# A change to a kernel

A Trainium2 kernel in raw Bass. Each change is traced through the code before it is run; then its result is given, and at the end why.

## The inputs

From the reference program:

~~~python
kernel_name = 'mk_conv_attn_hybrid_d2_conv_nchw128_12ba79'
~~~

The reference program's inputs, by name, type and shape:

~~~text
x: float32 [4, 128, 64, 64]
L0_conv_norm_w: float32 [128]
L0_conv_norm_b: float32 [128]
L0_conv_Wq: float32 [128, 128]
L0_conv_bq: float32 [128]
L0_conv_Wk: float32 [128, 128]
L0_conv_bk: float32 [128]
L0_conv_Wv: float32 [128, 128]
L0_conv_bv: float32 [128]
L0_conv_Wo: float32 [128, 128]
L0_conv_bo: float32 [128]
L1_attn_Wq: float32 [128, 128]
L1_attn_bq: float32 [128]
L1_attn_Wk: float32 [128, 128]
L1_attn_bk: float32 [128]
L1_attn_Wv: float32 [128, 128]
L1_attn_bv: float32 [128]
L1_ffn_router_w: float32 [128, 8]
L1_ffn_router_b: float32 [8]
L1_ffn_expert_w: float32 [8, 128, 128]
L1_ffn_expert_b: float32 [8, 128]
~~~

## The kernel

This version passes the check below. Parts that the changes do not touch are left out, as marked.

~~~python
import concourse.bass as bass
from concourse import mybir
from contextlib import ExitStack
def conv_attn_hybrid_kernel(nc, x, norm_w, norm_b, wq, bq, wk, bk, wv, bv_rows, wo, bo,
                            l1_wqT, l1_bq, l1_wkvT, l1_bkv_rows, router_w, router_b_rows,
                            expert_w, expert_b9, c_ident, c_center, c_mean, c_group, c_sel, c_lower,
                            c_edges, out):
    fp32, bf16, fp16, i32 = mybir.dt.float32, mybir.dt.bfloat16, mybir.dt.float16, mybir.dt.int32
    ALU = mybir.AluOpType
    ACT = mybir.ActivationFunctionType
    AX = mybir.AxisListType
    B, C, N = x.shape
    P = 128
    T = 512
    NCH = N // T
    NALL = B * NCH
    KT = N // P
    KG = 1024
    NG = N // KG
    SLOTS = (T // P) * NG
    HQ = 256
# ... lines 22 to 29 left out
    E = router_w.shape[1]
# ... lines 31 to 46 left out
    with ctx:
# ... lines 48 to 66 left out
        rw_s = sb("rw_s", [P, E])
# ... lines 68 to 97 left out
        tt = sb("tt", [P, 2, T])
# ... lines 99 to 108 left out
        t1 = sb("t1", [P, 2, T])
        lg, ex, em, gt = (sb(n, [P, 4, E]) for n in ("lg", "ex", "em", "gt"))
# ... lines 111 to 114 left out
        gT = sb("gT", [P, T], bf16)
        zg = sb("zg", [P, 2, T])
        osb = zg[:, 1, :]
        ob = sb("ob", [P, T])
        waste = sb("waste", [P, T], bf16)
        above, equal = (y[:, i * 4 * E * E:(i + 1) * 4 * E * E].rearrange("p (a n) -> p a n", a=4) for i in range(2))
        psS = pb("psS", [P, 2, KG])
        psO = pb("psO", [P, T])
        ps0 = pb("ps0", [P, T])
        ps1 = pb("ps1", [P, T])
        ps2 = pb("ps2", [P, T])
# ... lines 126 to 135 left out
        scores_ready, max_taken, max_joined, parts_scaled, probs_made = (
# ... lines 137 to 140 left out
        pv_done, heads_copied, layer0_out = (sem(n) for n in ("pv_done", "heads_copied", "layer0_out"))
        tokens_turned, summed, mean_made, squared, rsqrt_step = (
# ... lines 143 to 146 left out
        l1_q_made, l1_q_stored, l1_kv_made, l1_kv_stored, edges_masked, block_summed, window_added = (
            sem(n) for n in ("l1_q_made", "l1_q_stored", "l1_kv_made", "l1_kv_stored", "edges_masked",
                             "block_summed", "window_added"))
        window_scaled, attended, t1_ready, logits_made, gate_step, exps_made = (
            sem(n) for n in ("window_scaled", "attended", "t1_ready", "logits_made", "gate_step", "exps_made"))
        compared, tie_step, tied, weighed, part_step, parted = (
            sem(n) for n in ("compared", "tie_step", "tied", "weighed", "part_step", "parted"))
        gates_turned, gates_stored, gate_spread, gated, expert_done, result_ready, stored = (
            sem(n) for n in ("gates_turned", "gates_stored", "gate_spread", "gated", "expert_done",
# ... lines 156 to 160 left out
        late += [(dst[:, :], src) for dst, src in (
            (lower, c_lower), (wq1_s, l1_wqT), (wkv1_s, l1_wkvT), (bkv1_s, l1_bkv_rows), (rw_s, router_w),
# ... lines 163 to 166 left out
        def first_slot(n):
            return LEAD + SLOTS * n
        def side_slot(n):
            return first_slot(n) + SIDE_START - SLOTS
        SCORE_AT = {first_slot(n) + i: (n, i) for n in range(NALL) for i in range(SLOTS)}
        KEY_AT = {first_slot(NCH * b) - KEY_LEAD + g: (b, g) for b in range(B) for g in range(NG)}
        QUERY_AT = {max(0, first_slot(n) - QUERY_LEAD): n for n in range(NALL)}
        QUERY_LOW_AT = {slot + 1: n for slot, n in QUERY_AT.items()}
        VALUE_AT = {first_slot(NCH * b) + VALUE_SLOT + 2 * g: (b, g) for b in range(B) for g in range(NG)}
        PV_AT = {first_slot(n) + PV_START + UNIT * u + s: (n, u, s)
                 for n in range(NALL) for u in range(2) for s in range(UNIT)}
        SIDE_AT = {side_slot(n) + j: (n, j) for n in range(1, NALL + 4) for j in range(SLOTS)}
# ... lines 179 to 185 stand in the diff
        NORM_AT = {first_slot(NCH * b - 1) + NORM_SLOT + t: (b, t) for b in range(1, B) for t in range(NCH)}
        TOTAL_AT = {slot: (SLOTS * n + i) // NG for slot, (n, i) in SCORE_AT.items() if i % NG == NG - 1}
        RING = [("group", 0)]
        for slot in range(END):
            if slot in SCORE_AT:
                RING.append(("scores", SLOTS * SCORE_AT[slot][0] + SCORE_AT[slot][1]))
# ... lines 192 to 197 left out
        TURN = {job: r for r, job in enumerate(RING)}
        def bank(kind, i):
# ... lines 200 to 207 stand in the diff
                if b:
                    sp.wait_ge(q_made, NCH * (b - 1) + t + 1)
                    sp.wait_ge(v_made, NG * (b - 1) + t // 2 + 1)
                tile = slice(t * T, (t + 1) * T)
                sp.dma_start(h[:, tile], x[bass.ds(b, 1), :, tile].rearrange("a c n -> (a c) n")).then_inc(x_loaded[t], 16)
            def load_residual(n):
                if n >= 2:
                    sp.wait_ge(t1_ready, n - 1)
                c = n % NCH
                sp.dma_start(tt[:, n % 2, :], x[bass.ds(n // NCH, 1), :, c * T:(c + 1) * T].rearrange("a c n -> (a c) n")
                             ).then_inc(residual_loaded, 16)
            def store(m):
                sp.wait_ge(result_ready, m + 1)
                c = m % NCH
                sp.dma_start(out[bass.ds(m // NCH, 1), :, c * T:(c + 1) * T].rearrange("a c n -> (a c) n"),
                             ob[:, :]).then_inc(stored, 16)
            def turn(n, i):
                u, g = i // UNIT, i % NG
                k = SLOTS * n + i
# ... lines 227 to 234 left out
            for dst, src in early:
                sp.dma_start(dst, src).then_inc(consts_loaded, 16)
            sp.wait_ge(setup_step, SETUP_STEPS)
            for slot in range(END):
                if slot - DELAY in SCORE_AT:
                    turn(*SCORE_AT[slot - DELAY])
# ... lines 241 to 249 stand in the diff
        def rsqrt_seed(eng, s, step, base, k):
            eng.tensor_scalar(s[1].bitcast(i32), s[0].bitcast(i32), 1, None, ALU.logical_shift_right).then_inc(step, 1)
            eng.wait_ge(step, base + k + 1)
            eng.tensor_scalar(s[3].bitcast(i32), s[1].bitcast(i32), -1.0, RSQRT_SEED, ALU.mult, ALU.add).then_inc(step, 1)
            eng.tensor_scalar(s[0], s[0], -0.5, None, ALU.mult).then_inc(step, 1)
            return k + 3
        def rsqrt_newton(eng, s, step, base, k, halves):
            for _ in range(3):
                eng.wait_ge(step, base + k)
                eng.tensor_tensor(s[1], s[3], s[3], ALU.mult).then_inc(step, 1)
                eng.wait_ge(step, base + k + 1)
                eng.tensor_tensor(s[2], s[1], s[0], ALU.mult).then_inc(step, 1)
                eng.wait_ge(step, base + k + 2)
                eng.tensor_tensor(s[1], s[2], halves, ALU.add).then_inc(step, 1)
                eng.wait_ge(step, base + k + 3)
                eng.tensor_tensor(s[3], s[3], s[1], ALU.mult).then_inc(step, 1)
# ... lines 266 to 268 left out
        def _(pool):
# ... lines 270 to 273 left out
            def residual(m):
                pool.wait_ge(heads_copied, m + 1)
                pool.wait_ge(residual_loaded, 16 * (m + 1))
                nc.gpsimd.tensor_tensor(tt[:, m % 2, :], osb, tt[:, m % 2, :], ALU.add).then_inc(layer0_out, 1)
            def join_sums(t):
                p = t % 2
                pool.wait_ge(parts_scaled, t + 1)
                pool.wait_ge(probs_made, NG * t + NG)
                nc.gpsimd.tensor_tensor(prod[:, p, :], rowsum[:, p, :], rescale[:, p, :], ALU.mult).then_inc(total_made, 1)
                pool.wait_ge(total_made, 3 * t + 1)
                nc.gpsimd.tensor_tensor(prod[:, p, 0:2], prod[:, p, 0:2], prod[:, p, 2:4], ALU.add).then_inc(total_made, 1)
                pool.wait_ge(total_made, 3 * t + 2)
                nc.gpsimd.tensor_tensor(total[:, p:p + 1], prod[:, p, 0:1], prod[:, p, 1:2], ALU.add).then_inc(total_made, 1)
            def part_weights(t):
                p = t % 2
                pool.wait_ge(inverse_made, t + 1)
                nc.gpsimd.tensor_scalar(weight[:, p, :], rescale[:, p, :], inverse[:, p:p + 1], PTOP, ALU.mult,
                                        ALU.mult).then_inc(weights_made, 1)
            def ln_mean(k, m):
                pool.wait_ge(summed[k], m + 1)
                nc.gpsimd.tensor_scalar(nmean[k][:, :], tsum[k][:, :], -1.0 / C, None, ALU.mult).then_inc(mean_made[k], 1)
            def ln_rsqrt(k, m):
                s = [rsm[k][:, i, :] for i in range(4)]
                assert rsqrt_newton(nc.gpsimd, s, rsqrt_step[k], RSQRT_STEPS * m, 4, halves[:, :]) == RSQRT_STEPS
                if k == 0:
                    pool.wait_ge(rsqrt_step[0], RSQRT_STEPS * (m + 1))
                    nc.gpsimd.tensor_tensor(noff[:, :], nmean[0][:, :], s[3], ALU.mult).then_inc(offset_made, 1)
            def mask_edges(m):
                pool.wait_ge(l1_kv_stored, 2 * m + 2)
                for s in (0, 1):
                    last = nc.gpsimd.tensor_tensor(v3[:, :, 2 * s, :], v3[:, :, 1, :],
                                                   edges[:, s, :].unsqueeze(2).to_broadcast([P, 4, P]), ALU.mult)
                last.then_inc(edges_masked, 1)
            def break_ties(m):
                pool.wait_ge(compared, m + 1)
                nc.gpsimd.tensor_tensor(equal[:, :, :], equal[:, :, :],
                                        lower[:, :].unsqueeze(1).to_broadcast([P, 4, E * E]), ALU.mult).then_inc(tie_step, 1)
                pool.wait_ge(tie_step, m + 1)
                nc.gpsimd.tensor_tensor(above[:, :, :], above[:, :, :], equal[:, :, :], ALU.add).then_inc(tied, 1)
            def gate_parts(m):
# ... lines 314 to 316 left out
                part = [gparts[:, :, :].rearrange("p a (r n) -> p a r n", n=GROW)[:, :, :, q * E:(q + 1) * E]
                        for q in range(GPARTS)]
                nc.gpsimd.tensor_tensor(gt4[:, :, GPARTS, :], gt4[:, :, 0, :],
                                        rsm[1][:, 3, :].unsqueeze(2).to_broadcast([P, 4, E]), ALU.mult).then_inc(part_step, 1)
# ... lines 321 to 323 left out
                nc.gpsimd.tensor_tensor(gr[:, :, :, :], gt4[:, :, :, :], part[0], ALU.subtract).then_inc(part_step, 1)
                pool.wait_ge(part_step, 4 * m + 3)
# ... lines 326 to 350 stand in the diff
                if slot - 1 in TOTAL_AT:
                    part_weights(TOTAL_AT[slot - 1])
# ... lines 353 to 359 stand in the diff
                act.dma_start(dst, src).then_inc(consts_loaded, 16)
            act.wait_ge(consts_loaded, CONSTS)
            act.wait_ge(consts_made, 4)
            nc.scalar.activation(sel[GROWS:GROWS + E * GPARTS, :, :].rearrange("p a n -> p (a n)"), self32, ACT.Copy).then_inc(consts_made, 1)
            nc.scalar.activation(identb[:, :], ident[:, :], ACT.Copy).then_inc(consts_made, 1)
# ... lines 365 to 370 left out
            def normalise(b, t):
                if t == 0:
                    act.wait_ge(prep_step, PREP_STEPS * b + PREP_STEPS)
                tile = h[:, t * T:(t + 1) * T]
                nc.scalar.activation(tile, tile, ACT.Identity, bias=gsm[:, 6:7], scale=gsm[:, 5:6]).then_inc(h_ready, 1)
            def key_high(b, g):
                i = NG * b + g
                act.wait_ge(k_made, i + 1)
                nc.scalar.activation(kh[:, g * KG:(g + 1) * KG], bank("keys", i), ACT.Identity, bias=bk_c).then_inc(k_high, 1)
            def query_high(n):
                act.wait_ge(q_made, n + 1)
                nc.scalar.activation(qh[:, n % 2, :], ps1[:, :], ACT.Identity, bias=bq_c).then_inc(q_high, 1)
            def value_high(b, g):
                i = NG * b + g
                act.wait_ge(v_made, i + 1)
                nc.scalar.activation(vh[:, 8 * g:8 * g + 8, :], bank("values", i).rearrange("p (a n) -> p a n", a=8),
                                     ACT.Copy).then_inc(v_high, 1)
            def part_scales(n, i):
                t = (SLOTS * n + i) // NG
                act.wait_ge(max_joined, t + 1)
                nc.scalar.activation(rescale[:, t % 2, :], nb[:, t % 2, :], ACT.Exp, scale=-1.0,
                                     bias=nbm[:, t % 2:t % 2 + 1]).then_inc(parts_scaled, 1)
            def exponentiate(n, i):
# ... lines 394 to 398 left out
                nc.scalar.activation(probs[:, k % RP, :], bank("scores", k), ACT.Exp, scale=sc[:, :],
                                     bias=nb[:, t % 2, g:g + 1],
# ... lines 401 to 410 left out
            def copy_heads(n):
                act.wait_ge(pv_done, 2 * UNIT * (n + 1))
                if n >= 4:
                    act.wait_ge(expert_done, E * (n - 3))
                nc.scalar.activation(osb, psO[:, :], ACT.Identity, scale=vsc[:, :], bias=bo_c).then_inc(heads_copied, 1)
            def ln_sums(k, m):
                act.wait_ge(tokens_turned[k], m + 1)
                if m and k == 0:
                    act.wait_ge(scaled, m)
                if m and k == 1:
                    act.wait_ge(squared[1], m)
                for u in range(4):
                    part = slice(u * P, (u + 1) * P)
                    last = nc.scalar.activation(xt[k][:, part], ps0[:, part], ACT.Copy, accum_out=tsum[k][:, u:u + 1])
                last.then_inc(summed[k], 1)
            def ln_squares(k, m, dst):
                act.wait_ge(mean_made[k], m + 1)
                if k == 1 and m:
                    act.wait_ge(squared[1], m)
                    act.wait_ge(rsqrt_step[1], RSQRT_STEPS * (m - 1) + 1)
                for u in range(4):
                    part = slice(u * P, (u + 1) * P)
                    last = nc.scalar.activation(dst[:, part], xt[k][:, part], ACT.Square, bias=nmean[k][:, u:u + 1],
                                                accum_out=tsq[k][:, u:u + 1])
                last.then_inc(squared[k], 1)
            def ln_scale(m):
                act.wait_ge(offset_made, m + 1)
                for u in range(4):
                    part = slice(u * P, (u + 1) * P)
                    last = nc.scalar.activation(y[:, part], xt[0][:, part], ACT.Identity, scale=rsm[0][:, 3, u:u + 1],
                                                bias=noff[:, u:u + 1])
                last.then_inc(scaled, 1)
            def ln_store(m):
                act.wait_ge(norm_turned, m + 1)
                nc.scalar.activation(y[:, :], ps0[:, :], ACT.Copy).then_inc(normed, 1)
# ... lines 446 to 453 stand in the diff
                else:
                    for part in (0, 1):
                        last = nc.scalar.activation(mcur[:, part, :], mst[:, ring_slot(m, 1 + part), :], ACT.Copy,
                                                    scale=float(C) ** -0.5)
                last.then_inc(window_scaled, 1)
            def exp_logits(m):
                act.wait_ge(gate_step, GATE_STEPS * m + 4)
                nc.scalar.activation(ex[:, :, :], em[:, :, :], ACT.Exp).then_inc(exps_made, 1)
            def store_centred(i):
                act.wait_ge(centred, i + 1)
                dst = ew_s[:, 4 * i:4 * i + 4, :].rearrange("p a n -> p (a n)") if i < 2 else rw_s[:, :]
# ... lines 465 to 495 stand in the diff
                if slot - DELAY in SCORE_AT:
                    split_high(*SCORE_AT[slot - DELAY])
# ... lines 498 to 509 left out
                    store_centred(CENTRE_AT[slot])
                if slot in HEADS_AT:
                    copy_heads(HEADS_AT[slot])
# ... lines 513 to 519 stand in the diff
            def setup():
                k = 0
                def link(ins):
                    nonlocal k
                    ins.then_inc(setup_step, 1)
                    k += 1
                    dve.wait_ge(setup_step, k)
                dve.wait_ge(wv_turned, 1)
                link(v.tensor_copy(wv_t, ps0[:, 0:P]))
                link(v.tensor_copy(bv_c, ps1[:, 0:1]))
                dve.wait_ge(wvo_made, 1)
                link(v.tensor_copy(wvo_s[:, :], ps0[:, P:2 * P]))
                link(v.tensor_tensor(bo_c, bo_c, ps1[:, 1:2], ALU.add))
                dve.wait_ge(abs_made, 1)
                link(v.scalar_tensor_tensor(most, cabs[:, 0:1], XHAT_MAX, cabs[:, 1:2], ALU.mult, ALU.add))
# ... lines 535 to 562 left out
                def link(ins):
                    ins.then_inc(prep_step, 1)
                    link.k += 1
                    dve.wait_ge(prep_step, PREP_STEPS * b + link.k)
# ... lines 567 to 630 left out
            def ln_seed(k, m):
                dve.wait_ge(squared[k], m + 1)
                if k == 1 and m:
                    dve.wait_ge(parted, m)
                s = [rsm[k][:, i, :] for i in range(4)]
                v.tensor_scalar(s[0], tsq[k][:, :], 1.0 / C, LN_EPS, ALU.mult, ALU.add).then_inc(rsqrt_step[k], 1)
                dve.wait_ge(rsqrt_step[k], RSQRT_STEPS * m + 1)
                rsqrt_seed(v, s, rsqrt_step[k], RSQRT_STEPS * m, 1)
            def l1_keys_values(m, i):
                dve.wait_ge(l1_kv_made, 2 * m + i + 1)
                kv = ps0[:, :].rearrange("p (a n) -> p a n", a=2)
                v.tensor_tensor(k3[:, 2 * i:2 * i + 2, :], kv[:, :, 0:P],
                                bkv1_s[:, 0:P].unsqueeze(1).to_broadcast([P, 2, P]), ALU.add)
                v.tensor_tensor(v3[:, 2 * i:2 * i + 2, 1, :], kv[:, :, P:2 * P],
                                bkv1_s[:, P:2 * P].unsqueeze(1).to_broadcast([P, 2, P]), ALU.add).then_inc(l1_kv_stored, 1)
            def add_windows(m, i):
# ... lines 647 to 649 left out
                if m or i:
                    dve.wait_ge(window_added, 2 * m + i)
                if m % NCH == 0 and i == 0:
                    for part in (1, 2):
                        last = v.tensor_copy(mst[:, ring_slot(m, i + part), :], ps0[:, part * P:(part + 1) * P])
                    last.then_inc(window_added, 1)
                    return
                first = ring_slot(m, i)
                if first + 1 < WR:
                    have = mst[:, first:first + 2, :].rearrange("p a n -> p (a n)")
                    v.tensor_tensor(have, ps0[:, 0:2 * P], have, ALU.add)
                else:
                    for part in (0, 1):
                        have = mst[:, ring_slot(m, i + part), :]
                        v.tensor_tensor(have, ps0[:, part * P:(part + 1) * P], have, ALU.add)
# ... lines 665 to 671 stand in the diff
                    link.k += 1
                    dve.wait_ge(gate_step, GATE_STEPS * m + link.k)
                link.k = k0
                return link
            def gate_logits(m):
# ... lines 677 to 683 stand in the diff
                link(v.tensor_reduce(lm[:, :].unsqueeze(2), lg[:, :, :], AX.X, ALU.max))
                v.tensor_tensor(em[:, :, :], lg[:, :, :], lm[:, :].unsqueeze(2).to_broadcast([P, 4, E]),
                                ALU.subtract).then_inc(gate_step, 1)
            def gate_compare(m):
                dve.wait_ge(l1_q_made, min(m + 3, NALL))
                grid = [P, 4, E, E]
                other, own = lg[:, :, :].unsqueeze(2).to_broadcast(grid), lg[:, :, :].unsqueeze(3).to_broadcast(grid)
                v.tensor_tensor(above[:, :, :].rearrange("p a (e n) -> p a e n", e=E), other, own, ALU.is_gt)
                v.tensor_tensor(equal[:, :, :].rearrange("p a (e n) -> p a e n", e=E), other, own,
                                ALU.is_equal).then_inc(compared, 1)
            def gate_weights(m):
                dve.wait_ge(tied, m + 1)
                link = gate_chain(m, 4)
                link(v.tensor_reduce(rank[:, :, :].rearrange("p a n -> p (a n)").unsqueeze(2),
                                     above[:, :, :].rearrange("p a (e n) -> p (a e) n", e=E), AX.X, ALU.add))
                dve.wait_ge(exps_made, m + 1)
                link(v.scalar_tensor_tensor(gt[:, :, :], rank[:, :, :], 1.5, ex[:, :, :], ALU.is_lt, ALU.mult))
                link(v.tensor_reduce(es[:, :].unsqueeze(2), gt[:, :, :], AX.X, ALU.add))
                link(v.reciprocal(er[:, :], es[:, :]))
                thrice = [P, 4, GPARTS, E]
                v.tensor_tensor(gt4[:, :, 0:GPARTS, :], gt[:, :, :].unsqueeze(2).to_broadcast(thrice),
                                er[:, :].unsqueeze(2).unsqueeze(3).to_broadcast(thrice), ALU.mult).then_inc(weighed, 1)
                assert link.k == GATE_STEPS, link.k
            def gate_input(m, e):
                dve.wait_ge(gate_spread, E * m + e + 1)
                if e == 1:
# ... lines 710 to 745 stand in the diff
            dve.wait_ge(consts_loaded, CONSTS)
            dve.wait_ge(consts_made, 6)
# ... lines 748 to 750 left out
            for slot in range(END):
# ... lines 752 to 765 left out
                if slot in GROUP_AT:
                    copy_group_statistics(GROUP_AT[slot])
# ... lines 768 to 774 stand in the diff
        def _(pe):
            mm = nc.tensor.matmul
            pe.wait_ge(consts_loaded, CONSTS)
            pe.wait_ge(consts_made, 6)
            mm(ps1[:, 0:1], bv_s, ident[:, 0:1], start=True, stop=True)
            nc.tensor.transpose(ps0[:, 0:P], wv_s, ident[:, :]).then_inc(wv_turned, 1)
            pe.wait_ge(setup_step, 2)
            mm(ps1[:, 1:2], wo_s, bv_c, start=True, stop=True)
            mm(ps0[:, P:2 * P], wv_t, wo_s, start=True, stop=True).then_inc(wvo_made, 1)
            pe.wait_ge(abs_made, 4)
            pe.wait_ge(setup_step, 5)
            for i in range(3):
                last = mm(ps0[:, i:i + 1], wabs[:, i, :], most, start=True, stop=True)
            last.then_inc(bounds_made, 1)
            pe.wait_ge(setup_step, 7)
            mm(ps0[0:3, 0:P], bound, ident[:, :], start=True, stop=True).then_inc(bounds_turned, 1)
            pe.wait_ge(setup_step, 9)
            mm(ps0[:, 0:3], ones[0:3, :], amd, start=True, stop=True).then_inc(bounds_shared, 1)
            pe.wait_ge(setup_step, SETUP_STEPS)
            def bank_free(kind, i):
# ... lines 795 to 798 left out
                if before == "scores":
                    pe.wait_ge(probs_made, k + 1)
# ... lines 801 to 806 left out
            def group_statistics(b):
                bank_free("group", b)
                pe.wait_ge(prep_step, PREP_STEPS * b + NCH + 2)
                mm(bank("group", b)[:, 0:2], group[:, :], chst[:, :], start=True, stop=True).then_inc(group_summed, 1)
            def project_keys(b, g):
# ... lines 812 to 814 left out
                for u in range(2):
                    last = mm(bank("keys", i)[:, u * T:(u + 1) * T], wk_s[:, :], h[:, g * KG + u * T:g * KG + (u + 1) * T],
# ... lines 817 to 824 left out
            def project_values(b, g):
                i = NG * b + g
                bank_free("values", i)
                for u in range(8):
                    at = g * KG + u * P
                    last = mm(bank("values", i)[:, u * P:(u + 1) * P], h[:, at:at + P], wvo_s[:, :], start=True, stop=True)
                last.then_inc(v_made, 1)
            def scores(n, i):
# ... lines 833 to 839 left out
                dst = bank("scores", k)
                query = slice(i // NG * P, (i // NG + 1) * P)
                for q, key, first, final in ((qh, kh, True, False), (qh, kl, False, False), (ql, kh, False, True)):
                    for half in range(KG // T):
                        at = g * KG + half * T
                        last = mm(dst[:, half * T:(half + 1) * T], q[:, n % 2, query], key[:, at:at + T],
                                  start=first, stop=final)
                last.then_inc(scores_ready, 1)
            def values(n, u, s):
# ... lines 849 to 857 left out
                dst = psO[:, u * HQ:(u + 1) * HQ]
                for w in range(4):
# ... lines 860 to 863 left out
                    last = mm(dst, vl[:, kt, :], high, start=False, stop=(kt == KT - 1))
                last.then_inc(pv_done, 1)
            def turn_tokens(k, m, src, ready):
                pe.wait_ge(ready, m + 1)
                if k == 0 and m >= 2:
                    pe.wait_ge(summed[1], m - 1)
                for u in range(4):
                    last = nc.tensor.transpose(ps0[:, u * P:(u + 1) * P], src[:, u * P:(u + 1) * P], ident[:, :])
                last.then_inc(tokens_turned[k], 1)
            def turn_norm(m):
                pe.wait_ge(scaled, m + 1)
                for u in range(4):
                    last = nc.tensor.transpose(ps0[:, u * P:(u + 1) * P], y[:, u * P:(u + 1) * P], ident[:, :])
                last.then_inc(norm_turned, 1)
            def l1_queries(m):
                pe.wait_ge(l1_kv_stored, 2 * m + 2)
                mm(ps0[:, :], wq1_s[:, :], y[:, :], start=True, stop=True).then_inc(l1_q_made, 1)
            def l1_keys_values(m, i):
                pe.wait_ge(normed, m + 1)
                if i:
                    pe.wait_ge(l1_kv_stored, 2 * m + 1)
                for u in range(2):
                    last = mm(ps0[:, 2 * u * P:2 * (u + 1) * P], y[:, (2 * i + u) * P:(2 * i + u + 1) * P],
                              wkv1_s[:, :], start=True, stop=True)
                last.then_inc(l1_kv_made, 1)
            def l1_block(m, i):
                pe.wait_ge(edges_masked, m + 1)
                pe.wait_ge(l1_q_stored, m + 1)
                if i:
                    pe.wait_ge(window_added, 2 * m + 1)
                for u in range(2):
                    last = mm(ps0[:, 0:3 * P], k3[:, 2 * i + u, :],
                              v3[:, 2 * i + u, :, :].rearrange("p a n -> p (a n)"), start=(u == 0), stop=(u == 1))
# ... lines 897 to 902 stand in the diff
                              start=True, stop=True)
                last.then_inc(attended, 1)
# ... lines 905 to 914 stand in the diff
                    pe.wait_ge(centred_stored, i)
                src = ew_s[:, 4 * i:4 * i + 4, :].rearrange("p a n -> p (a n)") if i < 2 else rw_s[:, :]
# ... lines 917 to 966 stand in the diff
                    scores(*SCORE_AT[slot])
                if slot in KEY_AT:
# ... lines 969 to 975 left out
                if slot in CENTRE_AT:
                    centre(CENTRE_AT[slot])
# ... lines 978 to 984 stand in the diff
    from concourse.bass_utils import run_bass_kernel_spmd
    def arr(name):
        return np.ascontiguousarray(inputs[name])
# ... lines 988 to 1033 left out
~~~

## The check

Each version is built for the chip and then run in the instruction-level simulator with its race detector on. The run must end, and the outputs must be finite and agree with the reference within bounds. A version can fail by a data race, a semaphore race, a deadlock, NaN or inf, wrong values, a read of memory that it has not written, or a refusal by the build. The simulator fills memory that was never written with NaN and refuses most reads of bytes that still belong to an earlier tile.

## Change 1, to the kernel above

~~~diff
--- before.py
+++ after.py
@@ -179,7 +179,28 @@
         CENTRE_AT = {first_slot(0) + 8 + 2 * i: i for i in range(3)}
         HEADS_AT = {first_slot(n) + PV_START + 2 * UNIT - 1: n for n in range(NALL)}
         RESIDUAL_AT = {first_slot(n) + SIDE_START - 2: n for n in range(NALL)}
-        END = side_slot(NALL + 3) + 11
+        STEPS = {"residual": (1, 0), "turn0": (1, 1), "squares0": (1, 2), "norm0": (1, 3), "scale0": (1, 5), "back0": (1, 6),
+                 "pair0": (1, 7), "pair1": (1, 8), "queries": (1, 9), "block0": (1, 10), "block1": (1, 11),
+                 "sums": (2, 12), "attend": (2, 13), "turn1": (2, 15), "sums1": (3, 0), "squares1": (3, 3), "norm1": (3, 5),
+                 "router": (3, 9), "logits": (3, 10), "compare": (3, 11), "weights": (3, 12), "parts": (3, 13),
+                 "gates": (3, 15), "store_gates": (3, 15), "bias": (4, 0), "result": (4, 9), "store": (4, 10)}
+        STEPS.update({f"spread{e}": (4, e) for e in range(E)})
+        STEPS.update({f"expert{e}": (4, e + 1) for e in range(E)})
+        LAST = NALL - 1
+        CLOSER = {LAST - 1: {"router": (3, 6), "logits": (3, 7), "compare": (3, 8), "weights": (3, 9), "parts": (3, 9),
+                             "gates": (3, 10), "store_gates": (3, 10)},
+                  LAST: {"sums": (2, 0), "attend": (2, 1), "turn1": (2, 2), "sums1": (2, 4), "squares1": (2, 6),
+                         "norm1": (2, 11), "router": (2, 11), "logits": (2, 12), "compare": (2, 13), "weights": (2, 14),
+                         "parts": (2, 14), "gates": (2, 15), "store_gates": (3, 8), "bias": (3, 10), "result": (4, 2),
+                         "store": (4, 3)}}
+        CLOSER[LAST].update({f"spread{e}": (3 + (9 + e) // SLOTS, (9 + e) % SLOTS) for e in range(E)})
+        CLOSER[LAST].update({f"expert{e}": (3 + (10 + e) // SLOTS, (10 + e) % SLOTS) for e in range(E)})
+        DUE = {}
+        for m in range(NALL):
+            for step in STEPS:
+                lag, j = CLOSER.get(m, {}).get(step, STEPS[step])
+                DUE.setdefault((m + lag, j), {})[step] = m
+        END = side_slot(NALL + 3) + 4
         LOAD_AT = {first_slot(NCH * (b - 1) + t) + (-4 if t else 8): (b, t) for b in range(1, B) for t in range(NCH)}
         STAT_AT = {first_slot(NCH * (b - 1) + t) + (STAT_SLOT if t else 12): (b, t) for b in range(1, B) for t in range(NCH)}
         GROUP_AT = {first_slot(NCH * b - 1) + GROUP_SLOT: b for b in range(1, B)}
@@ -200,8 +221,10 @@
             return psS[:, TURN[kind, i] % 2, :]
         def ring_slot(m, i):
             return ((NB + 2) * (m // NCH) + 2 * (m % NCH) + i) % WR
-        def has(n, lag):
-            return lag <= n < NALL + lag
+        def t1_of(m):
+            return t1[:, m % 2, :] if m < LAST else h[:, 0:T]
+        def gate_bank(m):
+            return ps2 if m < LAST - 1 else psS[:, 0, 0:T]
         @block.sync
         def _(sp):
             def load_x(b, t):
@@ -241,9 +264,9 @@
                 if slot in LOAD_AT:
                     load_x(*LOAD_AT[slot])
                 if slot in SIDE_AT:
-                    n, j = SIDE_AT[slot]
-                    if j == 10 and has(n, 4):
-                        store(n - 4)
+                    due = DUE.get(SIDE_AT[slot], {})
+                    if "store" in due:
+                        store(due["store"])
                 if slot in RESIDUAL_AT:
                     load_residual(RESIDUAL_AT[slot])
             sp.wait_ge(stored, 16 * NALL)
@@ -326,25 +349,23 @@
                 nc.gpsimd.tensor_copy(part[1], gr[:, :, :, :]).then_inc(part_step, 1)
                 pool.wait_ge(part_step, 4 * m + 4)
                 nc.gpsimd.tensor_tensor(part[2], gr[:, :, :, :], part[1], ALU.subtract).then_inc(parted, 1)
-            def side(n, j):
-                if has(n, 1):
-                    if j == 0:
-                        residual(n - 1)
-                    if j == 1:
-                        ln_mean(0, n - 1)
-                    if j == 3:
-                        ln_rsqrt(0, n - 1)
-                    if j == 9:
-                        mask_edges(n - 1)
-                if has(n, 3):
-                    if j == 0:
-                        ln_mean(1, n - 3)
-                    if j == 5:
-                        ln_rsqrt(1, n - 3)
-                    if j == 11:
-                        break_ties(n - 3)
-                    if j == 13:
-                        gate_parts(n - 3)
+            def side(due):
+                if "residual" in due:
+                    residual(due["residual"])
+                if "turn0" in due:
+                    ln_mean(0, due["turn0"])
+                if "norm0" in due:
+                    ln_rsqrt(0, due["norm0"])
+                if "queries" in due:
+                    mask_edges(due["queries"])
+                if "sums1" in due:
+                    ln_mean(1, due["sums1"])
+                if "norm1" in due:
+                    ln_rsqrt(1, due["norm1"])
+                if "compare" in due:
+                    break_ties(due["compare"])
+                if "parts" in due:
+                    gate_parts(due["parts"])
             pool.wait_ge(consts_loaded, CONSTS)
             pool.wait_ge(consts_made, 6)
             for slot in range(END):
@@ -353,7 +374,7 @@
                 if slot in TOTAL_AT:
                     join_sums(TOTAL_AT[slot])
                 if slot in SIDE_AT:
-                    side(*SIDE_AT[slot])
+                    side(DUE.get(SIDE_AT[slot], {}))
         @block.scalar
         def _(act):
             for dst, src in late:
@@ -446,8 +467,10 @@
             def l1_query(m):
                 act.wait_ge(l1_q_made, m + 1)
                 nc.scalar.activation(q1[:, m % 2, :], ps0[:, :], ACT.Identity, bias=bq1_c).then_inc(l1_q_stored, 1)
-            def scale_window(m, tiles_added):
-                act.wait_ge(window_added, 2 * tiles_added)
+            def scale_window(m):
+                act.wait_ge(window_added, 2 * min(m + 2, NALL))
+                if m == LAST:
+                    act.wait_ge(attended, m)
                 first = ring_slot(m, 1)
                 if first + 1 < WR:
                     last = nc.scalar.activation(mcur[:, :, :], mst[:, first:first + 2, :], ACT.Copy, scale=float(C) ** -0.5)
@@ -465,31 +488,30 @@
                 nc.scalar.activation(dst, ps2[:, 0:dst.shape[1]], ACT.Copy).then_inc(centred_stored, 1)
             def store_gates(m):
                 act.wait_ge(gates_turned, m + 1)
-                nc.scalar.activation(gT[:, :], ps2[:, 0:T // 2].bitcast(bf16), ACT.Copy).then_inc(gates_stored, 1)
-            def side(n, j):
-                if has(n, 1):
-                    if j == 1:
-                        ln_sums(0, n - 1)
-                    if j == 2:
-                        ln_squares(0, n - 1, y)
-                    if j == 5:
-                        ln_scale(n - 1)
-                    if j == 6:
-                        ln_store(n - 1)
-                    if j == 9:
-                        l1_query(n - 1)
-                if has(n, 2):
-                    if j == 12:
-                        scale_window(n - 2, min(n, NALL))
-                if has(n, 3):
-                    if j == 0:
-                        ln_sums(1, n - 3)
-                    if j == 3:
-                        ln_squares(1, n - 3, waste)
-                    if j == 10:
-                        exp_logits(n - 3)
-                    if j == 15:
-                        store_gates(n - 3)
+                if m >= LAST - 1:
+                    act.wait_ge(gate_spread, E * m)
+                nc.scalar.activation(gT[:, :], gate_bank(m)[:, 0:T // 2].bitcast(bf16), ACT.Copy).then_inc(gates_stored, 1)
+            def side(due):
+                if "turn0" in due:
+                    ln_sums(0, due["turn0"])
+                if "squares0" in due:
+                    ln_squares(0, due["squares0"], y)
+                if "scale0" in due:
+                    ln_scale(due["scale0"])
+                if "back0" in due:
+                    ln_store(due["back0"])
+                if "queries" in due:
+                    l1_query(due["queries"])
+                if "sums" in due:
+                    scale_window(due["sums"])
+                if "sums1" in due:
+                    ln_sums(1, due["sums1"])
+                if "squares1" in due:
+                    ln_squares(1, due["squares1"], waste)
+                if "logits" in due:
+                    exp_logits(due["logits"])
+                if "store_gates" in due:
+                    store_gates(due["store_gates"])
             for t in range(NCH):
                 normalise(0, t)
             for slot in range(END):
@@ -513,7 +535,7 @@
                 if slot in NORM_AT:
                     normalise(*NORM_AT[slot])
                 if slot in SIDE_AT:
-                    side(*SIDE_AT[slot])
+                    side(DUE.get(SIDE_AT[slot], {}))
         @block.vector
         def _(dve):
             v = nc.vector
@@ -665,7 +687,7 @@
                 v.tensor_copy(mst[:, ring_slot(m, i + 2), :], ps0[:, 2 * P:3 * P]).then_inc(window_added, 1)
             def l1_residual(m):
                 dve.wait_ge(attended, m + 1)
-                v.tensor_tensor(t1[:, m % 2, :], ps0[:, :], tt[:, m % 2, :], ALU.add).then_inc(t1_ready, 1)
+                v.tensor_tensor(t1_of(m), ps0[:, :], tt[:, m % 2, :], ALU.add).then_inc(t1_ready, 1)
             def gate_chain(m, k0):
                 def link(ins):
                     ins.then_inc(gate_step, 1)
@@ -677,7 +699,7 @@
                 dve.wait_ge(logits_made, m + 1)
                 link = gate_chain(m, 0)
                 dve.wait_ge(rsqrt_step[1], RSQRT_STEPS * (m + 1))
-                link(v.tensor_tensor(lg[:, :, :], ps2[:, 0:4 * E].rearrange("p (a n) -> p a n", a=4),
+                link(v.tensor_tensor(lg[:, :, :], gate_bank(m)[:, 0:4 * E].rearrange("p (a n) -> p a n", a=4),
                                      rsm[1][:, 3, :].unsqueeze(2).to_broadcast([P, 4, E]), ALU.mult))
                 link(v.tensor_tensor(lg[:, :, :], lg[:, :, :],
                                      rb_s[:, :].unsqueeze(1).to_broadcast([P, 4, E]), ALU.add))
@@ -710,36 +732,38 @@
                     dve.wait_ge(layer0_out, min(m + 4, NALL))
                 if e >= 2:
                     dve.wait_ge(expert_done, E * m + e - 1)
-                v.tensor_tensor(zg[:, e % 2, :], ps2[:, :], t1[:, m % 2, :], ALU.mult).then_inc(gated, 1)
+                v.tensor_tensor(zg[:, e % 2, :], ps2[:, :], t1_of(m), ALU.mult).then_inc(gated, 1)
             def result(m):
                 dve.wait_ge(expert_done, E * m + E)
                 if m:
                     dve.wait_ge(stored, 16 * m)
-                v.tensor_tensor(ob[:, :], ps1[:, :], t1[:, m % 2, :], ALU.add).then_inc(result_ready, 1)
-            def side(n, j):
-                if has(n, 4):
-                    if j < E:
-                        gate_input(n - 4, j)
-                    if j == 9:
-                        result(n - 4)
-                if has(n, 1):
-                    if j == 3:
-                        ln_seed(0, n - 1)
-                    if j in (7, 8):
-                        l1_keys_values(n - 1, j - 7)
-                    if j in (10, 11):
-                        add_windows(n - 1, j - 10)
-                if has(n, 3):
-                    if j == 5:
-                        ln_seed(1, n - 3)
-                    if j == 10:
-                        gate_logits(n - 3)
-                    if j == 11:
-                        gate_compare(n - 3)
-                    if j == 12:
-                        gate_weights(n - 3)
-                if has(n, 2) and j == 13:
-                    l1_residual(n - 2)
+                v.tensor_tensor(ob[:, :], ps1[:, :], t1_of(m), ALU.add).then_inc(result_ready, 1)
+            def side(due):
+                for e in range(E):
+                    if f"spread{e}" in due:
+                        gate_input(due[f"spread{e}"], e)
+                if "result" in due:
+                    result(due["result"])
+                if "norm0" in due:
+                    ln_seed(0, due["norm0"])
+                if "pair0" in due:
+                    l1_keys_values(due["pair0"], 0)
+                if "pair1" in due:
+                    l1_keys_values(due["pair1"], 1)
+                if "block0" in due:
+                    add_windows(due["block0"], 0)
+                if "block1" in due:
+                    add_windows(due["block1"], 1)
+                if "norm1" in due:
+                    ln_seed(1, due["norm1"])
+                if "logits" in due:
+                    gate_logits(due["logits"])
+                if "compare" in due:
+                    gate_compare(due["compare"])
+                if "weights" in due:
+                    gate_weights(due["weights"])
+                if "attend" in due:
+                    l1_residual(due["attend"])
             for t in range(NCH):
                 tile_statistics(0, t)
             channel_statistics(0)
@@ -768,7 +792,7 @@
                 if slot - 1 in GROUP_AT:
                     group_norm(GROUP_AT[slot - 1])
                 if slot in SIDE_AT:
-                    side(*SIDE_AT[slot])
+                    side(DUE.get(SIDE_AT[slot], {}))
                 if slot in QUERY_LOW_AT:
                     query_low(QUERY_LOW_AT[slot])
         @block.tensor
@@ -897,6 +921,8 @@
                 last.then_inc(block_summed, 1)
             def l1_attend(m):
                 pe.wait_ge(window_scaled, m + 1)
+                if m:
+                    pe.wait_ge(summed[1], m)
                 pe.wait_ge(l1_q_stored, m + 1)
                 for i in range(2):
                     last = mm(ps0[:, 2 * i * P:2 * (i + 1) * P], mcur[:, i, :], q1[:, m % 2, 2 * i * P:2 * (i + 1) * P],
@@ -905,10 +931,13 @@
             def router(m):
                 pe.wait_ge(t1_ready, m + 1)
                 pe.wait_ge(centred_stored, 3)
-                if m:
+                if m >= LAST - 1:
+                    pe.wait_ge(probs_made, SLOTS * NALL)
+                    pe.wait_ge(gates_stored, m)
+                elif m:
                     pe.wait_ge(gated, E * m)
                 for u in range(4):
-                    last = mm(ps2[:, u * E:(u + 1) * E], t1[:, m % 2, u * P:(u + 1) * P], rw_s[:, :], start=True, stop=True)
+                    last = mm(gate_bank(m)[:, u * E:(u + 1) * E], t1_of(m)[:, u * P:(u + 1) * P], rw_s[:, :], start=True, stop=True)
                 last.then_inc(logits_made, 1)
             def centre(i):
                 if i:
@@ -917,50 +946,56 @@
                 mm(ps2[:, 0:src.shape[1]], y[:, 0:P], src, start=True, stop=True).then_inc(centred, 1)
             def turn_gates(m):
                 pe.wait_ge(parted, m + 1)
-                dst = ps2[:, 0:T // 2].bitcast(bf16)
+                dst = gate_bank(m)[:, 0:T // 2].bitcast(bf16)
                 for u in range(4):
                     last = nc.tensor.transpose(dst[:, u * P:(u + 1) * P], gparts[:, u, :], identb[:, :])
                 last.then_inc(gates_turned, 1)
             def expert_bias(m):
                 pe.wait_ge(gates_stored, m + 1)
                 pe.wait_ge(q_low, min(m + 6, NALL))
+                if m == LAST:
+                    pe.wait_ge(result_ready, m)
                 mm(ps1[:, :], eb_s[:, :], gT[:, :], start=True, stop=False)
             def spread_gate(m, e):
-                if e:
+                if m or e:
                     pe.wait_ge(gated, E * m + e)
+                pe.wait_ge(gates_stored, m + 1)
                 mm(ps2[:, :], sel[:, e, :], gT[:, :], start=True, stop=True).then_inc(gate_spread, 1)
             def expert(m, e):
                 pe.wait_ge(gated, E * m + e + 1)
                 mm(ps1[:, :], ew_s[:, e, :], zg[:, e % 2, :], start=False, stop=(e == E - 1)).then_inc(expert_done, 1)
-            def side(n, j):
-                if has(n, 4):
-                    if j == 0:
-                        expert_bias(n - 4)
-                    if j < E:
-                        spread_gate(n - 4, j)
-                    if 1 <= j <= E:
-                        expert(n - 4, j - 1)
-                if has(n, 3):
-                    if j == 9:
-                        router(n - 3)
-                    if j == 15:
-                        turn_gates(n - 3)
-                if has(n, 1):
-                    if j == 1:
-                        turn_tokens(0, n - 1, tt[:, (n - 1) % 2, :], layer0_out)
-                    if j == 6:
-                        turn_norm(n - 1)
-                    if j in (7, 8):
-                        l1_keys_values(n - 1, j - 7)
-                    if j == 9:
-                        l1_queries(n - 1)
-                    if j in (10, 11):
-                        l1_block(n - 1, j - 10)
-                if has(n, 2):
-                    if j == 13:
-                        l1_attend(n - 2)
-                    if j == 15:
-                        turn_tokens(1, n - 2, t1[:, n % 2, :], t1_ready)
+            def side(due):
+                if "bias" in due:
+                    expert_bias(due["bias"])
+                for e in range(E):
+                    if f"spread{e}" in due:
+                        spread_gate(due[f"spread{e}"], e)
+                    if e and f"expert{e - 1}" in due:
+                        expert(due[f"expert{e - 1}"], e - 1)
+                if f"expert{E - 1}" in due:
+                    expert(due[f"expert{E - 1}"], E - 1)
+                if "router" in due:
+                    router(due["router"])
+                if "gates" in due:
+                    turn_gates(due["gates"])
+                if "turn0" in due:
+                    turn_tokens(0, due["turn0"], tt[:, due["turn0"] % 2, :], layer0_out)
+                if "back0" in due:
+                    turn_norm(due["back0"])
+                if "pair0" in due:
+                    l1_keys_values(due["pair0"], 0)
+                if "pair1" in due:
+                    l1_keys_values(due["pair1"], 1)
+                if "queries" in due:
+                    l1_queries(due["queries"])
+                if "block0" in due:
+                    l1_block(due["block0"], 0)
+                if "block1" in due:
+                    l1_block(due["block1"], 1)
+                if "attend" in due:
+                    l1_attend(due["attend"])
+                if "turn1" in due:
+                    turn_tokens(1, due["turn1"], t1_of(due["turn1"]), t1_ready)
             group_statistics(0)
             for slot in range(END):
                 if slot in SCORE_AT:
@@ -978,7 +1013,7 @@
                 if slot in PV_AT:
                     values(*PV_AT[slot])
                 if slot in SIDE_AT:
-                    side(*SIDE_AT[slot])
+                    side(DUE.get(SIDE_AT[slot], {}))
 def kernel(**inputs):
     import numpy as np
     import concourse.bacc as bacc
~~~

### Trace

1. The diff in order.
 - Tables: STEPS, CLOSER, DUE; END shrinks by 7.
 - `t1_of`: the last chunk's t1 moves to `h[:, 0:T]`. `gate_bank`: the last two chunks' logits and turned gates move from ps2 to psS bank 0.
 - SP: store through DUE. Pool: side through DUE.
 - ACT: `scale_window` waits `attended`; `store_gates` waits `gate_spread`; side through DUE.
 - DVE: reads and writes use `t1_of` and `gate_bank`; side through DUE.
 - PE: `l1_attend` waits `summed[1]`; the router's wait splits; `expert_bias` waits `result_ready`; `spread_gate` waits `gated` and `gates_stored`; side through DUE.

2. Constants. `above` and `equal` need 2·4·E·E = T = 512 columns of y, so E = 8. The steps reach j = 15, so SLOTS = 16. Write L = LAST = NALL−1.

3. Does DUE reproduce the old schedule for m < L−1? Old "j == 12 has(n,2)" is sums (2,12), attend is (2,13), turn1 is (2,15), router (3,9), gates (3,15), spread e (4,e), expert e (4,e+1), result (4,9), store (4,10). All match. `min(m + 2, NALL)` equals the old `min(n, NALL)`. The order inside one slot also matches: DVE does gate inputs, result, then chunk n−1, n−3, n−2; PE does bias, spread j, expert j−1, router, gates and the rest.

4. Can one DUE cell hold a step for two chunks, losing one? At n = L+2, chunk L−1 has sums1 0, squares1 3, norm1 5, router 6, logits 7, compare 8, weights 9, gates 10. Chunk L has sums1 4, squares1 6, norm1 11, router 11, logits 12, compare 13, weights 14, gates 15. At n = L+3, spreads of L−1 take j 0..7 and experts 1..8; chunk L's spread0 is at 9 and expert0 at 10. Nothing collides.

5. Does END cut work? Chunk L: spread7 and expert6 at (L+4, 0), expert7 at 1, result 2, store 3. L+4 = NALL+3, and END = side_slot(NALL+3)+4 includes j = 3. `stored` reaches 16·NALL.

6. psS bank 0 (psS row 0, columns 0..511, one 2 KiB bank). Is it free? Side n = NALL+1 starts after every score is issued. `pe.wait_ge(probs_made, SLOTS * NALL)` waits for the last exponential, which follows the maxima. For m = L, `gates_stored >= L` means ACT has copied L−1's gates out, and DVE's logits read precedes that through `parted`. `turn_gates` waits `parted`, so it cannot cross the logits read. The bf16 view of 256 fp32 columns matches the ps2 form. No bank conflict.

7. ps2 around the split. Router L−1 no longer waits `gated`, but it does not write ps2. Spread(L−1, 0) waits `gated >= 8(L−1)`, spread(L, 0) waits `gated >= 8L`. Gates turned in ps2 for earlier chunks are covered by `gates_stored >= m+1`. Closed.

8. `h[:, 0:T]` as t1. Are projections still reading it? DVE writes it after `attended >= L+1`. PE issued all key, value and query projections earlier, and the Trainium skill's TensorE page states that matmuls complete in program order. The ACT normalisation precedes those projections. h receives x by plain HWDGE DMA and is an fp32-path operand like t1. The old slot t1[L%2] is still needed by chunk L−2's result at (L+2, 9), while chunk L's attend is at (L+2, 1); the new buffer separates these.

9. ps0 and mcur in the tail. ACT at (L+2, 0) runs scale_window(L) before ln_sums(1, L−1). Could it overwrite mcur under attend(L−1)? `act.wait_ge(attended, m)` with m = L closes that; attend(L−1) sits on PE at (L+1, 13). PE's attend(L) at j 1 writes ps0: `summed[1] >= L` waits for ACT's reads of turn1(L−1). turn1(L) then waits `t1_ready >= L+1`, after DVE's ps0 read.

10. Second layer norm buffers. ln_sums(1, L) at j 4 waits `squared[1] >= L`, made at j 3. Squares at j 6 wait `rsqrt_step[1] >= STEPS·(L−1)+1`, made by DVE at j 5. ln_seed(1, L) at j 11 waits `parted >= L`, from Pool at j 9, so rsm[1] and gt4 are free. All sources sit in earlier slots.

11. Gating buffers for L. Compare waits `l1_q_made >= NALL`, satisfied at (L+1, 9), so y is free. `ex` is rewritten after gate_step of chunk L, which follows DVE's weights(L−1). gparts: weights(L) follows router(L), which follows turn_gates(L−1) on PE. The left-out waits in `gate_parts` are not needed for that order.

12. gT is a single buffer. store_gates(L−1) at (L+2, 10) waits `gate_spread >= 8(L−1)`, finished at j 7 there. store_gates(L) at (L+3, 8) waits `gate_spread >= 8L`; all spreads of L−1, and its bias matmul before them, have finished. Expert matmuls do not read gT.

13. zg[:, 0] and result order at (L+3, 9). DVE runs gate_input(L, 0) before result(L−1). Is expert(L−1, 6) still reading zg[:, 0]? gate_input waits `gate_spread >= 8L+1`, whose matmul is issued after expert(L−1, 7); PE completes in order. For zg[:, 1] the result's `expert_done >= 8L` has passed, with `layer0_out >= NALL` for osb.

14. ps1. bias(L) at j 10 waits `result_ready >= L`, so DVE has read L−1's sum. It then precedes expert0(L) within that PE slot. For L−1, `gates_stored >= L` descends from weights(L−1), which DVE issues after result(L−2) inside slot j 9; the queue is strict FIFO. `start=True` clears bits only once for each chunk's bias and expert sum.

15. Deadlock. (L+3, 9): PE spread0 needs gates_stored from j 8; DVE gate_input follows, then result(L−1), then PE's bias at j 10. (L+4, 0): spread7 needs gated 8L+7 from (L+3, 15), then expert6 needs the same. ACT at j 8 needs PE's j 7. Every wait points backwards, or to an earlier action in the same slot. Each waited semaphore here has a single incrementing engine.

16. No fault follows. The riskiest access is the router of L−1 and L writing psS bank 0, closed by `pe.wait_ge(probs_made, SLOTS * NALL)` with `gates_stored`. Next is zg[:, 0] at (L+3, 9), closed by PE order behind `gate_spread`. The remaining risk lies in lines left out, such as another use of `has`. The forecast is a pass.

Verdict before the run: it passes the check (chance of passing: 86 in 100).

### Result

The version passed the check. It also gave the right result on a Trainium2 chip.

## Why change 1 passed

A near version failed with a data race:

~~~text
PsumBankConflict: PSUM bank conflict (core 0): Activation READ(psS) and the earlier PE WRITE(psS) both use PSUM bank 0, partitions 0-31, and nothing orders them: the earlier instruction is PE instruction #10919 and engine Activation is only synchronized with PE instructions through #10918.
Prior Instruction I-29095 :  PE Matmult wait:S[probs_made]>=512 out=[dt.float32@psS_set:[[2048, 128], [1, 8]]] in=[dt.float32@rw_s_set:[[8, 128], [1, 8]], dt.float32@h_set:[[4096, 128], [1, 128]]] start_tensor_calc=True stop_tensor_calc=True tile_size=(128, 128) tile_position=(0, 0) 
[cut]
~~~

From that version to this one:

~~~diff
--- before.py
+++ after.py
@@ -934,4 +934,5 @@
                 if m >= LAST - 1:
                     pe.wait_ge(probs_made, SLOTS * NALL)
+                    pe.wait_ge(gates_stored, m)
                 elif m:
                     pe.wait_ge(gated, E * m)
~~~

The likeliest break is psS bank 0, which `gate_bank` shares between the logits and turned gates of both last chunks. ACT's `store_gates(LAST - 1)` reads `gate_bank(m)[:, 0:T // 2]`. PE's next write to that bank is `router(LAST)`, which follows `turn_gates(LAST - 1)`.

`pe.wait_ge(gates_stored, m)` with m = LAST is met only after ACT's LAST-th `gates_stored` increment, from the copy of chunk LAST − 1. The logits read is older, through `parted`.

The near version lacks exactly that line. Its message names a PE matmult with `wait:S[probs_made]>=512`, eight output columns in psS and `h_set` as input. Only `router(LAST)` has that shape, since `t1_of` gives h for LAST alone. Activation is synchronized only through PE #10918, likely the last transpose, which `gates_turned` signals. The write is #10919. The message does not name the ACT instruction; likely it is the `store_gates(LAST - 1)` copy. `probs_made` was complete before and says nothing of that read.

The deciding rule is in the message and the Trainium skill's PSUM page: two engines on one bank and quadrant need an order. The near version on a chip: not run.

The trace in hindsight. The forecast was right. Step 6 decided it: it names `gates_stored >= L` as the proof that ACT has copied the gates of L−1 out, which is the line the near version lacks.

Step 15 is false in "Each waited semaphore here has a single incrementing engine": `rsqrt_step[k]` is incremented by DVE in `ln_seed` and by Pool in `rsqrt_newton`, two engines taking turns.

Step 2 infers SLOTS = 16 from the table. Step 6 rests partly on left-out lines for the score maxima. Step 16 guesses at another use of `has` in left-out lines; the pass settles that doubt.

To carry over. When a change lets successive chunks reuse one PSUM bank, check that each new PE write waits for the other engine's last read of the preceding chunk, not just for the bank's former user.
